# A change to a kernel

A Trainium2 kernel in raw Bass. Each change is traced through the code before it is run; then its result is given, and at the end why.

## The inputs

From the reference program:

~~~python
kernel_name = 'mk_flamingo_gated_d1_seqx_r4_7b5037'
~~~

The reference program's inputs, by name, type and shape:

~~~text
x: float32 [8, 512, 256]
ctx_1024: float32 [8, 512, 256]
g_xattn: float32 [1]
g_ffn: float32 [1]
L0_ffn_qweights: int32 [6, 256, 256]
L0_ffn_scales: float32 [6, 256, 16]
L0_ffn_biases: float32 [6, 256]
L0_ffn_lora_a: float32 [6, 32, 256]
L0_ffn_lora_b: float32 [6, 256, 32]
L0_ffn_ln_gamma: float32 [3, 256]
L0_ffn_ln_beta: float32 [3, 256]
~~~

## The kernel

This version passes the check below. Parts that the changes do not touch are left out, as marked.

~~~python
from contextlib import ExitStack
import numpy as np
import concourse.bass as bass
from concourse import mybir
from concourse.alu_op_type import AluOpType as ALU
F32 = mybir.dt.float32
BF16 = mybir.dt.bfloat16
I32 = mybir.dt.int32
F32R = mybir.dt.float32r
ACT = mybir.ActivationFunctionType
B, S, D = 8, 512, 256
HEADS, HD = 16, 16
P = 128
T = S // P
NF = D // P
C = 64
NC = P // C
HH = HEADS // NF
SLOTS = 2
PAIRS = B // SLOTS
UNITS = SLOTS * T
PAIR_W = 2 * HD
BLOCKS = 3
LORA_ROWS = 3
LAYERS = 2 * BLOCKS
RANK = 32
GROUP = 16
QUERY_TILES = 4
BIAS_ROWS = 65
LN_EPS = 1e-5
LN_PASSES = BLOCKS + 1
C_ID, C_DIAG, C_PICK, C_CAUSAL, C_END = 0, P, 2 * P, 3 * P, 3 * P + C
def build(nc, x_d, ctx_d, gates_d, q_d, scale_d, bias_d, la_d, lbt_d, vec_d, const_d, tab_d, out_d):
    es = ExitStack()
    with es:
        def sb(name, shape, dt=F32):
            return es.enter_context(nc.sbuf_tensor(name, shape, dt))
        def before(name, shape):
            with nc.sbuf_tensor(name, shape, F32) as t:
                return t
        def sem(name):
            return es.enter_context(nc.semaphore(name))
        def per_slot(name):
            return [sem(f"{name}{s}") for s in range(SLOTS)]
        const = sb("const", [P, C_END])
        ident = const[:, C_ID:C_ID + P]
        diag16 = const[:, C_DIAG:C_DIAG + P]
        pick = const[:, C_PICK:C_PICK + P].rearrange("p (c n) -> p c n", c=NC)
        causal = const[:, C_CAUSAL:C_CAUSAL + C]
        tab = sb("tab", [P, T, 4, D])
        vec = sb("vec", [P, 3, BLOCKS, NF])
        gate = sb("gate", [P, 2])
        tanh_gate = sb("tanh_gate", [P, 2])
        minus_half = sb("minus_half", [P, T])
        w1 = sb("w1", [P, BLOCKS, NF, D])
# ... lines 56 to 58 left out
        def weight(l):
            return w1[:, l // 2] if l % 2 == 0 else w2[:, l // 2]
# ... lines 61 to 63 left out
        ctx = sb("ctx", [P, SLOTS, T, D])
        v_chunk = sb("v_chunk", [P, SLOTS, T, HEADS, NC, HD])
        qr = sb("qr", [P, QUERY_TILES, D])
        kr = sb("kr", [P, SLOTS, T, D])
        q_prod = sb("q_prod", [P, 2, 2, D])
        k_prod = sb("k_prod", [P, 2, 2, D])
        qT = sb("qT", [P, SLOTS, NF, S])
        kT = sb("kT", [P, SLOTS, NF, S])
        q_wide = sb("q_wide", [P, SLOTS, NF, HH, S])
        u_exact = sb("u_exact", [P, NF, S])
        bias_h = u_exact[0:BIAS_ROWS].rearrange("p f n -> p (f n)")[:, 0:BLOCKS * D // 2].bitcast(BF16).rearrange(
# ... lines 75 to 92 left out
        state = shared[:, 0:2 * NF * S].rearrange("p (s r f n) -> p s r f n", s=SLOTS, r=4, f=NF)
        sT = shared[:, 2 * NF * S:3 * NF * S].rearrange("p (b h n) -> p b h n", b=2, h=HH)
        u_hi, u_lo = sb("u_hi", [P, NF, S], F32R), sb("u_lo", [P, NF, S], F32R)
        hT = [sb(f"h{s}", [P, NF, S]) for s in range(SLOTS - 1, -1, -1)][::-1]
# ... lines 97 to 100 left out
        la = shared[:, LAYERS * NF * D:(LAYERS * NF + 2) * D].rearrange("p (j o) -> p j o", j=2)
        lbt = shared[:, (LAYERS * NF + 2) * D:(LAYERS * NF + 4) * D].rearrange("p (j o) -> p j o", j=2)
        bank = [es.enter_context(nc.psum_tensor(f"bank{i}", [P, 512], F32)) for i in range(8)]
        const_in, vec_in, gate_in = sem("const_in"), sem("vec_in"), sem("gate_in")
        tab_in = [sem(f"tab_in{i}") for i in range(T // 2)]
        q_in, lora_in, bias_in = sem("q_in"), sem("lora_in"), sem("bias_in")
        scale_in = [sem(f"scale_in{k}") for k in range(NF)]
        x_in, ctx_in, wide_in = per_slot("x_in"), per_slot("ctx_in"), per_slot("wide_in")
        zn_moved = sem("zn_moved")
        v_zero, v_ready, wide_zero, ones_set, half_set = sem("v_zero"), sem("v_ready"), sem("wide_zero"), sem("ones_set"), sem("half_set")
        gate_tanh = sem("gate_tanh")
        bias_rounded, bias_rest, bias_set = sem("bias_rounded"), sem("bias_rest"), sem("bias_set")
        w_deq, w_scaled, lora_ps, w_ready = sem("w_deq"), sem("w_scaled"), sem("lora_ps"), sem("w_ready")
        x_stat, x_sum, x_mean, x_var = sem("x_stat"), sem("x_sum"), sem("x_mean"), sem("x_var")
        x_ve, x_rs, rg_ready = sem("x_ve"), sem("x_rs"), sem("rg_ready")
        q_mul, q_ready, k_mul, k_ready = sem("q_mul"), sem("q_ready"), sem("k_mul"), sem("k_ready")
        q_centred = sem("q_centred")
        t_ps, t_ev = sem("t_ps"), sem("t_ev")
        score_ps, score_ev = sem("score_ps"), sem("score_ev")
        state_ps, state_ev = sem("state_ps"), sem("state_ev")
        intra_ps, intra_ev = sem("intra_ps"), sem("intra_ev")
        tok_ps, x1_ready = sem("tok_ps"), sem("x1_ready")
        ln_st, ln_mv, ln_ve, ln_rs, ln_nb = sem("ln_st"), sem("ln_mv"), sem("ln_ve"), sem("ln_rs"), sem("ln_nb")
        zn_ready = sem("zn_ready")
        h_ps, h_ev_act, h_ev_dve = sem("h_ps"), sem("h_ev_act"), sem("h_ev_dve")
        y1_ps, z_ps, y2_ps, h_res = sem("y1_ps"), sem("z_ps"), sem("y2_ps"), sem("h_res")
        u_gelu = sem("u_gelu")
        u_lo_ready = [sem(f"u_lo_ready{f}") for f in range(NF)]
        w2_round, w2_rest = sem("w2_round"), sem("w2_rest")
        o_ps, o_ev = sem("o_ps"), sem("o_ev")
        x_v = x_d.rearrange("b (t p) d -> b p t d", p=P)
        ctx_v = ctx_d.rearrange("b (t p) d -> b p t d", p=P)
        out_v = out_d.rearrange("b (t p) d -> b p t d", p=P)
        def ln_event(k, s, d):
            return (k * SLOTS + s) * 2 + d
        LN_EVENTS = LN_PASSES * SLOTS * 2
        block = es.enter_context(nc.Block())
        @block.sync
        def _(sp):
            def load_x(p, s):
                sp.dma_start(x[:, s], x_v[SLOTS * p + s]).then_inc(x_in[s], 16)
            def load_ctx(p, s):
                sp.dma_start(ctx[:, s], ctx_v[SLOTS * p + s]).then_inc(ctx_in[s], 16)
            def load_tables(i):
                sp.dma_start(tab[:, 2 * i:2 * i + 2], tab_d[:, 2 * i:2 * i + 2]).then_inc(tab_in[i], 16)
            def spread_queries(p, s):
                sp.wait_ge(t_ev, 2 * UNITS * p + 2 * T * (s + 1))
                for h in range(HH):
                    rows = slice(h * HD, (h + 1) * HD)
                    sp.dma_start(q_wide[rows, s, :, h, :], qT[rows, s]).then_inc(wide_in[s], 16)
            def pair(p, more):
                if more:
                    for s in range(SLOTS):
                        sp.wait_ge(x1_ready, UNITS * p + T * (s + 1))
                        load_x(p + 1, s)
                        load_ctx(p + 1, s)
                    for s in range(SLOTS):
                        spread_queries(p + 1, s)
                for s in range(SLOTS):
                    sp.wait_ge(o_ev, 2 * SLOTS * p + 2 * (s + 1))
                    sp.dma_start(out_v[SLOTS * p + s], zn[:, s]).then_inc(zn_moved, 16)
            load_x(0, 0)
# ... lines 163 to 170 left out
            for k in range(NF):
                sp.dma_start(w_scale[:, k, :],
                             scale_d[k * groups:(k + 1) * groups].unsqueeze(1).broadcast_to([groups, GROUP, LAYERS * D])
                             ).then_inc(scale_in[k], 16)
            for s in range(SLOTS):
                sp.wait_ge(wide_zero, s + 1)
                spread_queries(0, s)
            with sp.Fori(0, PAIRS - 1) as p:
                pair(p, True)
            pair(PAIRS - 1, False)
            sp.wait_ge(zn_moved, 16 + 16 * SLOTS * PAIRS)
        @block.gpsimd
        def _(pool):
            def prepare_k(p, s, t):
                n = UNITS * p + T * s + t
                pool.wait_ge(ctx_in[s], 16 * p + 16)
                pool.tensor_tensor(k_prod[:, t % 2], ctx[:, s, t, :].unsqueeze(1).broadcast_to([P, 2, D]),
                                   tab[:, t, 2:4, :], ALU.mult).then_inc(k_mul, 1)
                pool.wait_ge(k_mul, n + 1)
                pairs = k_prod[:, t % 2].rearrange("p a (i r) -> p a i r", r=2)
                pool.tensor_tensor(kr[:, s, t, :].rearrange("p (i r) -> p i r", r=2), pairs[:, 0],
                                   pairs[:, 1, :, ::-1], ALU.add).then_inc(k_ready, 1)
            def prepare_q(p, s, t):
                n = UNITS * p + T * s + t
                u = T * s + t
                centred = qr[:, u % QUERY_TILES, :]
                pool.wait_ge(q_centred, n - UNITS + 1)
                pool.tensor_tensor(q_prod[:, t % 2], centred.unsqueeze(1).broadcast_to([P, 2, D]),
                                   tab[:, t, 0:2, :], ALU.mult).then_inc(q_mul, 1)
                pool.wait_ge(q_mul, n + 1)
                pairs = q_prod[:, t % 2].rearrange("p a (i r) -> p a i r", r=2)
                pool.tensor_tensor(centred.rearrange("p (i r) -> p i r", r=2), pairs[:, 0],
                                   pairs[:, 1, :, ::-1], ALU.add).then_inc(q_ready, 1)
            def gate_rows(p, s):
                pool.wait_ge(x_ve, SLOTS * p + s + 1)
                pool.tensor_tensor(xrs[:, s, :], xve[:, s, :], minus_half[:, :], ALU.pow).then_inc(x_rs, 1)
                pool.wait_ge(x_rs, SLOTS * p + s + 1)
                pool.tensor_tensor(row_gate[:, s, :], xrs[:, s, :], tanh_gate[:, 0:1].broadcast_to([P, T]),
                                   ALU.mult).then_inc(rg_ready, 1)
            def inverse_std(p, e):
                s, d = e // 2 % SLOTS, e % 2
                n = LN_EVENTS * p + e
                pool.wait_ge(ln_ve, 2 * n + 2)
                pool.tensor_tensor(rs[:, s, d], ve[:, s, d], minus_half[:, 0:2], ALU.pow).then_inc(ln_rs, 1)
                pool.wait_ge(ln_rs, n + 1)
                pool.tensor_tensor(nb[:, s, d], nm[:, s, d], rs[:, s, d], ALU.mult).then_inc(ln_nb, 1)
            def u_rest(p, blk, s):
                n = (BLOCKS * p + blk) * SLOTS + s
                pool.wait_ge(u_gelu, 2 * NF * n + 4)
                pool.tensor_tensor(u_lo[:, 1], u_exact[:, 1], u_hi[:, 1].bitcast(F32),
                                   ALU.subtract).then_inc(u_lo_ready[1], 1)
            def pair(p, more):
                for d in range(2):
                    inverse_std(p, ln_event(0, 0, d))
                for t in range(T - 1) if more else []:
                    prepare_k(p + 1, 0, t)
                for d in range(2):
                    inverse_std(p, ln_event(0, 1, d))
                    if more and d == 0:
                        prepare_k(p + 1, 0, T - 1)
                for blk in range(BLOCKS):
                    for s in range(SLOTS):
                        inverse_std(p, ln_event(blk + 1, s, 0))
                        if s == 1:
                            u_rest(p, blk, 0)
                        elif blk >= 1:
                            u_rest(p, blk - 1, 1)
                        inverse_std(p, ln_event(blk + 1, s, 1))
                        what, slot, t0 = ((prepare_q, 0, 0), (prepare_q, 0, 2), (prepare_k, 1, 0), (prepare_q, 1, 0),
                                          (prepare_k, 1, 2), (prepare_q, 1, 2))[SLOTS * blk + s]
                        for t in (t0, t0 + 1) if more else ():
                            what(p + 1, slot, t)
                for s in range(SLOTS) if more else []:
                    gate_rows(p + 1, s)
            def bias_less_row(j):
                pool.wait_ge(bias_set, j + 2)
                pool.tensor_tensor(bias_f, bias_f, bias_h[:, :, :], ALU.subtract).then_inc(bias_rest, 1)
            pool.memset(minus_half[:, :], -0.5).then_inc(half_set, 1)
            pool.memset(ones[:, :], 1.0).then_inc(ones_set, 1)
            pool.memset(q_wide[:, 0].rearrange("p f h s -> p (f h s)"), 0.0).then_inc(wide_zero, 1)
            for s in range(SLOTS):
                for t in range(T):
# ... lines 253 to 260 left out
            bias_less_row(1)
            pool.memset(q_wide[:, 1].rearrange("p f h s -> p (f h s)"), 0.0).then_inc(wide_zero, 1)
            for b in range(BLOCKS):
                pool.wait_ge(w2_round, b + 1)
                pool.tensor_tensor(w2_lo[:, b], w2[:, b], w2_hi[:, b].bitcast(F32), ALU.subtract).then_inc(w2_rest, 1)
            with pool.Fori(0, PAIRS - 1) as p:
                pair(p, True)
            pair(PAIRS - 1, False)
        @block.scalar
        def _(act):
            act.dma_start(const[:, :], const_d).then_inc(const_in, 16)
            act.dma_start(bias_f, bias_d.partition_broadcast(BIAS_ROWS)).then_inc(bias_in, 16)
            act.dma_start(la[0:LORA_ROWS * RANK], la_d).then_inc(lora_in, 16)
# ... lines 274 to 276 left out
            def normalise(p, e, src):
                s, d = e // 2 % SLOTS, e % 2
                act.wait_ge(ln_nb, LN_EVENTS * p + e + 1)
                for i in range(2):
                    act.activation(zn[:, s, 2 * d + i, :], src(s, d, i), ACT.Identity,
                                   bias=nb[:, s, d, i:i + 1], scale=rs[:, s, d, i:i + 1]).then_inc(zn_ready, 1)
            def from_x1(s, d, i):
                return x1[:, s, 2 * d + i, :]
            def from_y1(s, d, i):
                return bank[2 * s + d][:, i * D:(i + 1) * D]
            def evacuate_intra(p, u):
                act.wait_ge(intra_ps, 2 * UNITS * p + 2 * u + 2)
                if u >= 2:
                    act.wait_ge(tok_ps, UNITS * p + u - 1)
                act.activation(intra[:, u % 2].rearrange("p g n -> p (g n)"), bank[2 + u % 2][:, 0:256],
                               ACT.Copy).then_inc(intra_ev, 1)
            def spread_values(p, s, chunks=range(NC)):
                act.wait_ge(ctx_in[s], 16 * p + 16)
                for c in chunks:
                    rows = slice(c * C, (c + 1) * C)
                    act.activation(v_chunk[rows, s, :, :, c, :].rearrange("p t h e -> p (t h) e"),
                                   ctx[rows, s].rearrange("p t (h e) -> p (t h) e", e=HD),
                                   ACT.Copy).then_inc(v_ready, 1)
            def gelu(p, blk, s):
                n = (BLOCKS * p + blk) * SLOTS + s
                act.wait_ge(z_ps, n + 1)
                for dst in (u_hi, u_exact):
                    for f in range(NF):
                        act.activation(dst[:, f, :], bank[4 + 2 * s + f][:, :], ACT.Gelu,
                                       bias=vec[:, 1, blk, f:f + 1], scale=vec[:, 0, blk, f:f + 1]).then_inc(u_gelu, 1)
            def evacuate_qk(p, u, src):
                s, t = u // T, u % T
                act.wait_ge(t_ps, UNITS * p + u + 1)
                halves = src[:, :].rearrange("p (a n) -> p a n", a=4)
                cols = slice(t * P, (t + 1) * P)
                act.activation(qT[:, s, :, cols], halves[:, 0:NF], ACT.Copy).then_inc(t_ev, 1)
                act.activation(kT[:, s, :, cols], halves[:, NF:2 * NF], ACT.Copy).then_inc(t_ev, 1)
            def centre_queries(p, s, t):
                n = UNITS * p + T * s + t
                act.wait_ge(x_mean, UNITS // 2 * p + T // 2 * s + t // 2 + 1)
                act.wait_ge(t_ps, n + 2 - QUERY_TILES)
                for i in range(t, t + 2):
                    act.activation(qr[:, (T * s + i) % QUERY_TILES, :], x[:, s, i, :], ACT.Identity,
                                   bias=minus_mean[:, s, i:i + 1], scale=1.0).then_inc(q_centred, 1)
            def evacuate_h(p, s, f):
                act.wait_ge(h_ps, 3 * p + (f + 1 if s == 0 else 3))
                act.activation(hT[s][:, f, :], bank[6][:, :], ACT.Copy).then_inc(h_ev_act, 1)
            def pair(p, more):
                for u in range(UNITS):
                    evacuate_intra(p, u)
                    if u == T:
                        act.wait_ge(zn_moved, 16 + 16 * SLOTS * p)
                        for d in range(2):
                            normalise(p, ln_event(0, 0, d), from_x1)
                    if T < u < T + 1 + NF:
                        evacuate_h(p, 0, u - T - 1)
                normalise(p, ln_event(0, 1, 0), from_x1)
                if more:
                    centre_queries(p + 1, 0, 0)
                normalise(p, ln_event(0, 1, 1), from_x1)
                normalise(p, ln_event(1, 0, 0), from_y1)
                evacuate_h(p, 1, 0)
                normalise(p, ln_event(1, 0, 1), from_y1)
                for blk in range(BLOCKS):
                    for s in range(SLOTS):
                        e = SLOTS * blk + s
                        gelu(p, blk, s)
                        if blk + s < BLOCKS:
                            normalise(p, ln_event(blk + 1 + s, 1 - s, 0), from_y1)
                            if more and e in (0, 2, 3):
                                centre_queries(p + 1, *{0: (0, 2), 2: (1, 0), 3: (1, 2)}[e])
                            if more and e in (1, 4):
                                spread_values(p + 1, 0, range(e // 4, e // 4 + 1))
                            normalise(p, ln_event(blk + 1 + s, 1 - s, 1), from_y1)
                        if more and e in (1, 2):
                            for j in range(2):
                                evacuate_qk(p + 1, 2 * (e - 1) + j, bank[4 + 2 * s + j])
                for u in range(T, UNITS) if more else []:
                    evacuate_qk(p + 1, u, bank[u % 2])
                    if u == T + 1:
                        spread_values(p + 1, 1)
            act.wait_ge(const_in, 16)
            act.activation(v_chunk[:, :, :, :, :, :].rearrange("p s t h c e -> p (s t h c) e"),
                           const[:, 0:HD].unsqueeze(1).broadcast_to([P, SLOTS * T * HEADS * NC, HD]),
                           ACT.Copy, scale=0.0).then_inc(v_zero, 1)
            act.wait_ge(gate_in, 16)
            act.activation(tanh_gate[:, :], gate[:, :], ACT.Tanh).then_inc(gate_tanh, 1)
            act.wait_ge(v_zero, 1)
            spread_values(0, 0)
            def bias_part(j):
                act.activation(bias_h[:, :, :], bias_f, ACT.Copy).then_inc(bias_rounded, 1)
                act.wait_ge(bias_rounded, j + 1)
                act.activation(bias_rows[32 * j:32 * j + 1], bias_h[32 * j:32 * j + 1], ACT.Copy).then_inc(bias_set, 1)
            act.wait_ge(bias_in, 16)
            act.wait_ge(bias_set, 1)
            for u in range(UNITS):
                evacuate_qk(0, u, bank[6 + u % 2])
                if u == 1:
                    bias_part(0)
                if u == T - 1:
                    act.wait_ge(q_in, 16)
                    act.wait_ge(zn_moved, 16)
                    for l in range(LAYERS):
                        src = q_int[:, 2 * l:2 * l + 2, :] if l < 4 else q_int2[:, 2 * l - 8:2 * l - 6, :]
                        act.activation(weight(l), src, ACT.Copy, bias=-1.0, scale=1.0 / 7.5).then_inc(w_deq, 1)
                if u == T + 1:
                    act.wait_ge(bias_rest, 1)
                    bias_part(1)
            spread_values(0, 1)
            act.wait_ge(bias_rest, 2)
            bias_part(2)
            act.wait_ge(w_ready, LAYERS)
            act.wait_ge(bias_set, 4)
            for b in range(BLOCKS):
                act.activation(w2_hi[:, b], w2[:, b], ACT.Copy).then_inc(w2_round, 1)
            act.wait_ge(vec_in, 16)
            with act.Fori(0, PAIRS - 1) as p:
                pair(p, True)
            pair(PAIRS - 1, False)
        @block.vector
        def _(dve):
            def x_statistics(p, s, t):
                n = UNITS * p + T * s + t
                m = UNITS // 2 * p + T // 2 * s + t // 2
                two = slice(t, t + 2)
                dve.wait_ge(x_in[s], 16 * p + 16)
                for i in range(t, t + 2):
                    dve.bn_stats(xstat[:, s, i, :], x[:, s, i, :]).then_inc(x_stat, 1)
                dve.wait_ge(x_stat, n + 2)
                dve.tensor_tensor(xsum[:, s, two], xstat[:, s, two, 1], xstat[:, s, two, 4],
                                  ALU.add).then_inc(x_sum, 1)
# ... lines 408 to 421 left out
            def prepare_first_q(s, t):
                dve.wait_ge(x_mean, T // 2 * s + t // 2 + 1)
                for i in range(t, t + 2):
                    dve.scalar_tensor_tensor(q_prod[:, i % 2], x[:, s, i, :].unsqueeze(1).broadcast_to([P, 2, D]),
                                             minus_mean[:, s, i:i + 1], tab[:, i, 0:2, :], ALU.add,
                                             ALU.mult).then_inc(q_mul, 1)
# ... lines 428 to 451 left out
            def x1_statistics(p, u):
                dve.wait_ge(x1_ready, UNITS * p + u + 1)
                statistics(p, ln_event(0, u // T, u % T // 2), lambda s, d, i: x1[:, s, 2 * d + i, :],
                           range(u % 2, u % 2 + 1))
            def y1_statistics(p, blk, s, halves=range(2)):
                for d in halves:
                    dve.wait_ge(y1_ps, ((BLOCKS * p + blk) * SLOTS + s) * 2 + d + 1)
                    statistics(p, ln_event(blk + 1, s, d), lambda s, d, i: bank[2 * s + d][:, i * D:(i + 1) * D])
            def evacuate_scores(p, i):
                dve.wait_ge(score_ps, 2 * UNITS * p + i + 1)
                if i >= 2:
                    dve.wait_ge(intra_ps, 2 * UNITS * p + i - 1)
                dve.tensor_tensor(sT[:, i % 2], bank[i % 2][:, :].rearrange("p (h n) -> p h n", h=HH),
                                  causal.unsqueeze(1).broadcast_to([P, HH, C]), ALU.mult).then_inc(score_ev, 1)
            def evacuate_state(p, s, k):
                n = (NC * T - 1) * (SLOTS * p + s) + k
                dve.wait_ge(state_ps, n + 1)
                u_read = T * s + (k - 3) // NC
                if k >= 3:
                    dve.wait_ge(tok_ps, UNITS * p + u_read + 1)
                quarters = [P, NF, P // PAIR_W, PAIR_W]
                dve.tensor_tensor(
                    state[:, s, (k + 1) % 4].rearrange("p f (j n) -> p f j n", n=PAIR_W),
                    bank[6 + s][:, 0:NF * PAIR_W].rearrange("p (f n) -> p f n", f=NF).unsqueeze(2).broadcast_to(quarters),
                    diag16.rearrange("p (j n) -> p j n", n=PAIR_W).unsqueeze(1).broadcast_to(quarters),
                    ALU.mult).then_inc(state_ev, 1)
            def residual_x1(p, u):
                s, t = u // T, u % T
                dve.wait_ge(tok_ps, UNITS * p + u + 1)
                dve.scalar_tensor_tensor(x1[:, s, t, :], bank[4 + u % 2][:, 0:256], row_gate[:, s, t:t + 1],
                                         x[:, s, t, :], ALU.mult, ALU.add).then_inc(x1_ready, 1)
            def evacuate_h(p):
                dve.wait_ge(h_ps, 3 * p + 3)
                dve.tensor_copy(hT[1][:, 1, :], bank[7][:, :]).then_inc(h_ev_dve, 1)
            def u_rest(p, blk, s, f=0):
                n = (BLOCKS * p + blk) * SLOTS + s
                dve.wait_ge(u_gelu, 2 * NF * n + NF + f + 1)
                dve.tensor_tensor(u_lo[:, f], u_exact[:, f], u_hi[:, f].bitcast(F32),
                                  ALU.subtract).then_inc(u_lo_ready[f], 1)
            def residual_h(p, blk, s):
                n = (BLOCKS * p + blk) * SLOTS + s
                for f in range(NF):
                    dve.wait_ge(y2_ps, NF * n + f + 1)
                    dve.scalar_tensor_tensor(hT[s][:, f, :], bank[2 * s + f][:, :], vec[:, 2, blk, f:f + 1],
                                             hT[s][:, f, :], ALU.add, ALU.add).then_inc(h_res, 1)
            def output(p, s):
                for d in range(2):
                    dve.wait_ge(o_ps, (SLOTS * p + s) * 2 + d + 1)
                    dve.scalar_tensor_tensor(zn[:, s, 2 * d:2 * d + 2, :].rearrange("p t d -> p (t d)"),
                                             bank[4 + 2 * s + d][:, :], tanh_gate[:, 1:2],
                                             x1[:, s, 2 * d:2 * d + 2, :].rearrange("p t d -> p (t d)"),
                                             ALU.mult, ALU.add).then_inc(o_ev, 1)
            def pair(p, more):
                dve.wait_ge(rg_ready, SLOTS * (p + 1))
                for i in range(2 * UNITS):
                    u, f = i // 2, i % 2
                    evacuate_scores(p, i)
                    if i >= 1 and (i - 1) % (NC * T) < NC * T - 1:
                        evacuate_state(p, (i - 1) // (NC * T), (i - 1) % (NC * T))
                    if f == 1 and u >= 1:
                        residual_x1(p, u - 1)
                        x1_statistics(p, u - 1)
                if more:
                    x_statistics(p + 1, 0, 0)
                residual_x1(p, UNITS - 1)
                x1_statistics(p, UNITS - 1)
                y1_statistics(p, 0, 0)
                evacuate_h(p)
                if more:
                    x_statistics(p + 1, 0, 2)
                for blk in range(BLOCKS):
                    for s in range(SLOTS):
                        if blk + s < BLOCKS:
                            y1_statistics(p, blk + s, 1 - s, range(0, 1))
                            u_rest(p, blk, s)
                            y1_statistics(p, blk + s, 1 - s, range(1, 2))
                        else:
                            for f in range(NF):
                                u_rest(p, blk, s, f)
                            output(p, 0)
                        residual_h(p, blk, s)
                        if more and (blk, s) in ((0, 0), (0, 1)):
                            x_statistics(p + 1, 1, 2 * s)
                output(p, 1)
# ... lines 536 to 555 left out
            with dve.Fori(0, PAIRS - 1) as p:
                pair(p, True)
            pair(PAIRS - 1, False)
        @block.tensor
        def _(pe):
            def transpose_qk(p, u, dst):
                s, t = u // T, u % T
                pe.wait_ge(q_ready, UNITS * p + u + 1)
                pe.wait_ge(k_ready, UNITS * p + u + 1)
                for a, src in enumerate((qr[:, u % QUERY_TILES], kr[:, s, t])):
                    for f in range(NF):
                        col = (a * NF + f) * P
                        last = pe.transpose(dst[:, col:col + P], src[:, f * P:(f + 1) * P], ident)
                last.then_inc(t_ps, 1)
            def scores(p, i):
                u, f = i // 2, i % 2
                s, t = u // T, u % T
                if u % T == 0 and f == 0:
                    pe.wait_ge(wide_in[s], 16 * HH * (p + 1))
                    pe.wait_ge(t_ev, 2 * UNITS * (p + 1))
                    pe.wait_ge(v_ready, NC * (SLOTS * p + s + 1))
                    pe.wait_ge(ctx_in[s], 16 * (p + 1))
                if i >= 2:
                    pe.wait_ge(score_ev, 2 * UNITS * p + i - 1)
                for c in range(NC):
                    cols = slice(t * P + c * C, t * P + (c + 1) * C)
                    last = pe.matmul(bank[i % 2][c * C:(c + 1) * C, :], kT[:, s, f, cols], q_wide[:, s, f, :, cols],
                                     start=True, stop=True)
                last.then_inc(score_ps, 1)
            def update_state(p, s, k):
                t, c = k // NC, k % NC
                n = (NC * T - 1) * (SLOTS * p + s) + k
                if k >= 1:
                    pe.wait_ge(state_ev, n)
                elif s == 0:
                    pe.wait_ge(t_ev, 2 * UNITS * (p + 1))
                for f in range(NF):
                    for j in range(P // PAIR_W):
                        heads = slice(HH * f + 2 * j, HH * f + 2 * j + 2)
                        cols = slice(PAIR_W * j, PAIR_W * (j + 1))
                        last = pe.matmul(bank[6 + s][cols, f * PAIR_W:(f + 1) * PAIR_W],
                                         kr[:, s, t, f * P + PAIR_W * j:f * P + PAIR_W * (j + 1)],
                                         v_chunk[:, s, t, heads, c, :],
                                         start=(k == 0 and f == 0), stop=(k == NC * T - 2), skip_group_check=True)
                last.then_inc(state_ps, 1)
            def intra_chunk(p, i):
                u, f = i // 2, i % 2
                s, t = u // T, u % T
                pe.wait_ge(score_ev, 2 * UNITS * p + i + 1)
                if f == 0 and u >= 2:
                    pe.wait_ge(intra_ev, UNITS * p + u - 1)
                for h in range(HH):
                    head = HH * f + h
                    j, g = head % 4, head // 4
                    last = pe.matmul(bank[2 + u % 2][32 * j:32 * (j + 1), g * C:(g + 1) * C],
                                     v_chunk[:, s, t, head].rearrange("p c e -> p (c e)"), sT[:, i % 2, h, :],
                                     start=True, stop=True)
                last.then_inc(intra_ps, 1)
            def to_tokens(p, u):
                s, t = u // T, u % T
                pe.wait_ge(intra_ev, UNITS * p + u + 1)
                if u >= 2:
                    pe.wait_ge(x1_ready, UNITS * p + u - 1)
                k = min(NC * t, NC * T - 2)
                pe.wait_ge(state_ev, (NC * T - 1) * (SLOTS * p + s) + k + 1)
                out = bank[4 + u % 2]
                for c in range(NC):
                    chunk = NC * t + c
                    rows = slice(c * C, (c + 1) * C)
                    first = True
                    if chunk > 0:
                        for f in range(NF):
                            pe.matmul(out[rows, f * P:(f + 1) * P], qT[:, s, f, chunk * C:(chunk + 1) * C],
                                      state[:, s, chunk % 4, f, :], start=first, stop=False, skip_group_check=True)
                            first = False
                    for g in range(HEADS // 4):
                        last = pe.matmul(out[rows, g * C:(g + 1) * C], intra[:, u % 2, g, :], pick[:, c, :],
                                         start=first, stop=True, skip_group_check=True)
                        first = False
                last.then_inc(tok_ps, 1)
            def transpose_half(dst, s, f):
                for t in range(T):
                    last = pe.transpose(dst[:, t * P:(t + 1) * P], zn[:, s, t, f * P:(f + 1) * P], ident)
                return last
            def h_to_features(p):
                pe.wait_ge(zn_ready, 2 * LN_EVENTS * p + 2 * ln_event(0, 1, 1) + 2)
                pe.wait_ge(h_ev_act, 3 * p + NF)
                for f in range(NF):
                    last = transpose_half(bank[6 + f], 1, f)
                last.then_inc(h_ps, 1)
            def h_half_to_features(p, f):
                if f == 0:
                    pe.wait_ge(zn_ready, 2 * LN_EVENTS * p + 2 * ln_event(0, 0, 1) + 2)
                else:
                    pe.wait_ge(h_ev_act, 3 * p + f)
                transpose_half(bank[6], 0, f).then_inc(h_ps, 1)
            def linear1_head(p, blk, s, t):
                n = (BLOCKS * p + blk) * SLOTS + s
                if t == 0 and blk == 0:
                    pe.wait_ge(h_ev_act, 3 * p + NF + s)
                    if s == 1:
                        pe.wait_ge(h_ev_dve, p + 1)
                elif blk > 0 and t % 2 == 0:
                    pe.wait_ge(h_res, NF * (n - SLOTS) + 1 + t // 2)
                if blk == 0 and s == 0 and t == 0:
                    pe.wait_ge(bias_set, 4)
                    pe.wait_ge(ones_set, 1)
                out = bank[2 * s + t // 2][:, (t % 2) * D:(t % 2 + 1) * D]
                pe.matmul(out, ones[:, :], bias_rows[:, blk, :], start=(t % 2 == 0), stop=False, skip_group_check=True)
                pe.matmul(out, hT[s][:, 0, t * P:(t + 1) * P], w1[:, blk, 0, :], start=False, stop=False,
                          skip_group_check=True)
            def linear1_tail(p, blk, s, t):
                n = (BLOCKS * p + blk) * SLOTS + s
                if blk > 0 and t == 0:
                    pe.wait_ge(h_res, NF * (n - SLOTS) + 2)
                out = bank[2 * s + t // 2][:, (t % 2) * D:(t % 2 + 1) * D]
                last = pe.matmul(out, hT[s][:, 1, t * P:(t + 1) * P], w1[:, blk, 1, :], start=False, stop=True,
                                 skip_group_check=True)
                if t % 2 == 1:
                    last.then_inc(y1_ps, 1)
            def linear1(p, blk, s, tiles=range(T)):
                for t in tiles:
                    linear1_head(p, blk, s, t)
                    linear1_tail(p, blk, s, t)
            def z_to_features(p, blk, s, d, more):
                pe.wait_ge(zn_ready, 2 * LN_EVENTS * p + 2 * ln_event(blk + 1, s, d) + 2)
                e = SLOTS * blk + s
                if more and d == 0 and e in (3, 4):
                    pe.wait_ge(t_ev, 2 * UNITS * (p + 1) + 4 * (e - 3) + 4)
                for f in range(NF):
                    for t in range(2 * d, 2 * d + 2):
                        last = pe.transpose(bank[4 + 2 * s + f][:, t * P:(t + 1) * P],
                                            zn[:, s, t, f * P:(f + 1) * P], ident)
                if d == 1:
                    last.then_inc(z_ps, 1)
            def linear2(p, blk, s):
                n = (BLOCKS * p + blk) * SLOTS + s
                if blk == 0 and s == 0:
                    pe.wait_ge(w2_rest, BLOCKS)
                pe.wait_ge(u_gelu, 2 * NF * n + NF)
                for f in range(NF):
                    for i, (w, k) in enumerate((w, k) for k in range(NF) for w in (w2_hi, w2_lo)):
                        pe.matmul(bank[2 * s + f][:, :], w[:, blk, k, f * P:(f + 1) * P], u_hi[:, k, :],
                                  start=(i == 0), stop=False)
                for f in range(NF):
                    for k in range(NF):
                        if f == 0:
                            pe.wait_ge(u_lo_ready[k], n + 1)
                        last = pe.matmul(bank[2 * s + f][:, :], w2_hi[:, blk, k, f * P:(f + 1) * P], u_lo[:, k, :],
                                         start=False, stop=(k == NF - 1))
                    last.then_inc(y2_ps, 1)
            def h_to_tokens(p, s):
                n = (BLOCKS * p + BLOCKS - 1) * SLOTS + s
                for f in range(NF):
                    pe.wait_ge(h_res, NF * n + f + 1)
                    for t in range(T):
                        col = (t % 2) * D + f * P
                        last = pe.transpose(bank[4 + 2 * s + t // 2][:, col:col + P],
                                            hT[s][:, f, t * P:(t + 1) * P], ident)
                        if f == NF - 1 and t % 2 == 1:
                            last.then_inc(o_ps, 1)
            def transpose_next(p, s, free, turn):
                for j in range(2):
                    u = T * s + 2 * turn + j
                    if s == 1 and turn == 1:
                        pe.wait_ge(t_ev, 2 * UNITS * (p + 1) + 2 * (u - 2) + 2)
                    transpose_qk(p + 1, u, bank[free + j])
            def pair(p, more):
                for i in range(2 * UNITS):
                    u, f = i // 2, i % 2
                    scores(p, i)
                    if i >= 1:
                        intra_chunk(p, i - 1)
                        if (i - 1) % (NC * T) < NC * T - 1:
                            update_state(p, (i - 1) // (NC * T), (i - 1) % (NC * T))
                    if f == 0 and T + 2 <= u < T + 2 + NF:
                        h_half_to_features(p, u - T - 2)
                    if f == 1 and u >= 1:
                        to_tokens(p, u - 1)
                intra_chunk(p, 2 * UNITS - 1)
                to_tokens(p, UNITS - 1)
                linear1(p, 0, 0)
                h_to_features(p)
                for blk in range(BLOCKS):
                    for s in range(SLOTS):
                        other = blk + s < BLOCKS
                        z_to_features(p, blk, s, 0, more)
                        for t in range(2) if other else []:
                            linear1_head(p, blk + s, 1 - s, t)
                        z_to_features(p, blk, s, 1, more)
                        if other:
                            for t in range(2):
                                linear1_tail(p, blk + s, 1 - s, t)
                            linear1(p, blk + s, 1 - s, range(2, T))
                        else:
                            h_to_tokens(p, 0)
                            if more:
                                transpose_next(p, 1, 0, 0)
                        linear2(p, blk, s)
                        e = SLOTS * blk + s
                        if more and e in (1, 2):
                            transpose_next(p, 0, 4 + 2 * s, e - 1)
                if more:
                    transpose_next(p, 1, 0, 1)
                h_to_tokens(p, 1)
            def lora_product(l):
                rows = slice(RANK * (l % LORA_ROWS), RANK * (l % LORA_ROWS + 1))
                for k in range(NF):
                    last = pe.matmul(bank[l][:, k * D:(k + 1) * D], la[rows, l // LORA_ROWS, k * P:(k + 1) * P],
                                     lbt[rows, l // LORA_ROWS, :], start=True, stop=True)
                last.then_inc(lora_ps, 1)
            pe.wait_ge(const_in, 16)
            pe.wait_ge(lora_in, 32)
            for u in range(UNITS):
                if u >= 2:
                    pe.wait_ge(t_ev, 2 * u - 2)
                transpose_qk(0, u, bank[6 + u % 2])
                if u == 1 or u == 3:
                    for l in range(LAYERS // 2 * (u // 2), LAYERS // 2 * (u // 2 + 1)):
                        lora_product(l)
            pe.wait_ge(w_ready, LAYERS)
            with pe.Fori(0, PAIRS - 1) as p:
                pair(p, True)
            pair(PAIRS - 1, False)
def constants():
# ... lines 781 to 784 left out
    base = ((np.arange(0, HD, 2, dtype=f) + f(0.4 * HD)) / f(1.4 * HD)).astype(np.float64)
    scale = base[None, :] ** (pos.astype(np.float64) / 512.0)[:, None]
    inv_freq = (1.0 / 10000.0 ** (np.arange(HD // 2, dtype=f) / f(HD // 2))).astype(f)
    angle = (pos[:, None] * inv_freq[None, :]).astype(f).astype(np.float64)
    decay = gamma[None, :] ** (pos.astype(np.float64) - S // 2)[:, None]
    def table(trig, sign, scl, dec):
        return dec[:, :, None, None] * (trig * scl)[:, None, :, None] * np.array(sign)[None, None, None, :]
    tabs = [table(np.cos(angle), [1, 1], scale, decay), table(np.sin(angle), [1, -1], scale, decay),
            table(np.cos(angle), [1, 1], 1 / scale, 1 / decay), table(np.sin(angle), [1, -1], 1 / scale, 1 / decay)]
    tab = np.stack([a.reshape(T, P, D) for a in tabs], axis=2).transpose(1, 0, 2, 3)
    i = np.arange(P)
    const = np.zeros((P, C_END), f)
    const[:, C_ID:C_ID + P] = np.eye(P)
    const[:, C_DIAG:C_DIAG + P] = i[:, None] // HD == i[None, :] // HD
    for c in range(NC):
        for j in range(4):
            for e in range(HD):
                const[32 * j + HD * c + e, C_PICK + c * C + HD * j + e] = 1
    const[:, C_CAUSAL:C_CAUSAL + C] = np.arange(C)[None, :] >= i[:, None] % C
    return const, np.ascontiguousarray(tab.astype(f))
def kernel(x, ctx_1024, g_xattn, g_ffn, L0_ffn_qweights, L0_ffn_scales, L0_ffn_biases, L0_ffn_lora_a, L0_ffn_lora_b,
           L0_ffn_ln_gamma, L0_ffn_ln_beta):
    import concourse.bacc as bacc
    from concourse.bass_utils import run_bass_kernel_spmd
    def c(a):
        return np.ascontiguousarray(a)
    def rows_below(a):
        return c(a.reshape(-1, LORA_ROWS, RANK, D).transpose(1, 2, 0, 3).reshape(LORA_ROWS * RANK, -1, D))
    const, tab = constants()
    q, biases = np.asarray(L0_ffn_qweights), np.asarray(L0_ffn_biases)
    vec = np.stack([np.asarray(L0_ffn_ln_gamma), np.asarray(L0_ffn_ln_beta), biases[1::2]])
    arrays = {
# ... lines 817 to 823 left out
        "vectors": c(vec.reshape(3, BLOCKS, NF, P).transpose(3, 0, 1, 2)),
        "const": const, "tables": tab,
    }
    nc = bacc.Bacc("TRN2", target_bir_lowering=False, num_devices=1)
    args = [nc.dram_tensor(f"in_{k}", a.shape, mybir.dt.from_np(a.dtype), kind="ExternalInput").ap()
            for k, a in arrays.items()]
    out = nc.dram_tensor("out", (B, S, D), F32, kind="ExternalOutput").ap()
# ... lines 831 to 834 left out
~~~

## The check

Each version is built for the chip and then run in the instruction-level simulator with its race detector on. The run must end, and the outputs must be finite and agree with the reference within bounds. A version can fail by a data race, a semaphore race, a deadlock, NaN or inf, wrong values, a read of memory that it has not written, or a refusal by the build. The simulator fills memory that was never written with NaN and refuses most reads of bytes that still belong to an earlier tile.

## Change 1, to the kernel above

~~~diff
--- before.py
+++ after.py
@@ -15,6 +15,7 @@
 NF = D // P
 C = 64
 NC = P // C
+KEYS = 32
 HH = HEADS // NF
 SLOTS = 2
 PAIRS = B // SLOTS
@@ -116,7 +117,7 @@
         q_mul, q_ready, k_mul, k_ready = sem("q_mul"), sem("q_ready"), sem("k_mul"), sem("k_ready")
         q_centred = sem("q_centred")
         t_ps, t_ev = sem("t_ps"), sem("t_ev")
-        score_ps, score_ev = sem("score_ps"), sem("score_ev")
+        score_ps, score_ev, scores_zero = sem("score_ps"), sem("score_ev"), sem("scores_zero")
         state_ps, state_ev = sem("state_ps"), sem("state_ev")
         intra_ps, intra_ev = sem("intra_ps"), sem("intra_ev")
         tok_ps, x1_ready = sem("tok_ps"), sem("x1_ready")
@@ -318,6 +319,13 @@
                 for i in range(t, t + 2):
                     act.activation(qr[:, (T * s + i) % QUERY_TILES, :], x[:, s, i, :], ACT.Identity,
                                    bias=minus_mean[:, s, i:i + 1], scale=1.0).then_inc(q_centred, 1)
+            def zero_scores():
+                for b in range(2):
+                    for c in range(NC):
+                        rows = slice(c * C + KEYS, (c + 1) * C)
+                        act.activation(bank[b][rows, :].rearrange("p (h n) -> p h n", h=HH)[:, :, 0:KEYS],
+                                       const[rows, 0:KEYS].unsqueeze(1).broadcast_to([KEYS, HH, KEYS]),
+                                       ACT.Copy, scale=0.0).then_inc(scores_zero, 1)
             def evacuate_h(p, s, f):
                 act.wait_ge(h_ps, 3 * p + (f + 1 if s == 0 else 3))
                 act.activation(hT[s][:, f, :], bank[6][:, :], ACT.Copy).then_inc(h_ev_act, 1)
@@ -352,9 +360,11 @@
                             for j in range(2):
                                 evacuate_qk(p + 1, 2 * (e - 1) + j, bank[4 + 2 * s + j])
                 for u in range(T, UNITS) if more else []:
-                    evacuate_qk(p + 1, u, bank[u % 2])
+                    evacuate_qk(p + 1, u, bank[(0, 6)[(u - T) // 2] + u % 2])
                     if u == T + 1:
-                        spread_values(p + 1, 1)
+                        zero_scores()
+                if more:
+                    spread_values(p + 1, 1)
             act.wait_ge(const_in, 16)
             act.activation(v_chunk[:, :, :, :, :, :].rearrange("p s t h c e -> p (s t h c) e"),
                            const[:, 0:HD].unsqueeze(1).broadcast_to([P, SLOTS * T * HEADS * NC, HD]),
@@ -386,6 +396,7 @@
             act.wait_ge(bias_rest, 2)
             bias_part(2)
             act.wait_ge(w_ready, LAYERS)
+            zero_scores()
             act.wait_ge(bias_set, 4)
             for b in range(BLOCKS):
                 act.activation(w2_hi[:, b], w2[:, b], ACT.Copy).then_inc(w2_round, 1)
@@ -498,7 +509,7 @@
                 for d in range(2):
                     dve.wait_ge(o_ps, (SLOTS * p + s) * 2 + d + 1)
                     dve.scalar_tensor_tensor(zn[:, s, 2 * d:2 * d + 2, :].rearrange("p t d -> p (t d)"),
-                                             bank[4 + 2 * s + d][:, :], tanh_gate[:, 1:2],
+                                             bank[4 + d][:, :], tanh_gate[:, 1:2],
                                              x1[:, s, 2 * d:2 * d + 2, :].rearrange("p t d -> p (t d)"),
                                              ALU.mult, ALU.add).then_inc(o_ev, 1)
             def pair(p, more):
@@ -571,16 +582,21 @@
                 u, f = i // 2, i % 2
                 s, t = u // T, u % T
                 if u % T == 0 and f == 0:
+                    if s == 0:
+                        pe.wait_ge(scores_zero, 2 * NC * (p + 1))
                     pe.wait_ge(wide_in[s], 16 * HH * (p + 1))
                     pe.wait_ge(t_ev, 2 * UNITS * (p + 1))
                     pe.wait_ge(v_ready, NC * (SLOTS * p + s + 1))
                     pe.wait_ge(ctx_in[s], 16 * (p + 1))
                 if i >= 2:
                     pe.wait_ge(score_ev, 2 * UNITS * p + i - 1)
+                out = bank[i % 2][:, :].rearrange("p (h n) -> p h n", h=HH)
                 for c in range(NC):
-                    cols = slice(t * P + c * C, t * P + (c + 1) * C)
-                    last = pe.matmul(bank[i % 2][c * C:(c + 1) * C, :], kT[:, s, f, cols], q_wide[:, s, f, :, cols],
-                                     start=True, stop=True)
+                    for late in range(C // KEYS):
+                        key, end = t * P + c * C + late * KEYS, t * P + (c + 1) * C
+                        rows = slice(c * C + late * KEYS, c * C + (late + 1) * KEYS)
+                        last = pe.matmul(out[rows, :, late * KEYS:C], kT[:, s, f, key:key + KEYS],
+                                         q_wide[:, s, f, :, key:end], start=True, stop=True)
                 last.then_inc(score_ps, 1)
             def update_state(p, s, k):
                 t, c = k // NC, k % NC
@@ -706,19 +722,19 @@
                     last.then_inc(y2_ps, 1)
             def h_to_tokens(p, s):
                 n = (BLOCKS * p + BLOCKS - 1) * SLOTS + s
+                if s == 1:
+                    pe.wait_ge(o_ev, 2 * SLOTS * p + 2)
                 for f in range(NF):
                     pe.wait_ge(h_res, NF * n + f + 1)
                     for t in range(T):
                         col = (t % 2) * D + f * P
-                        last = pe.transpose(bank[4 + 2 * s + t // 2][:, col:col + P],
+                        last = pe.transpose(bank[4 + t // 2][:, col:col + P],
                                             hT[s][:, f, t * P:(t + 1) * P], ident)
                         if f == NF - 1 and t % 2 == 1:
                             last.then_inc(o_ps, 1)
             def transpose_next(p, s, free, turn):
                 for j in range(2):
                     u = T * s + 2 * turn + j
-                    if s == 1 and turn == 1:
-                        pe.wait_ge(t_ev, 2 * UNITS * (p + 1) + 2 * (u - 2) + 2)
                     transpose_qk(p + 1, u, bank[free + j])
             def pair(p, more):
                 for i in range(2 * UNITS):
@@ -756,7 +772,7 @@
                         if more and e in (1, 2):
                             transpose_next(p, 0, 4 + 2 * s, e - 1)
                 if more:
-                    transpose_next(p, 1, 0, 1)
+                    transpose_next(p, 1, 6, 1)
                 h_to_tokens(p, 1)
             def lora_product(l):
                 rows = slice(RANK * (l % LORA_ROWS), RANK * (l % LORA_ROWS + 1))
~~~

### Trace

1. Hunks in order.
- `KEYS = 32`: new constant.
- `scores_zero`: new semaphore.
- `zero_scores()` on ACT: four activations into banks 0 and 1, partitions 32-63 and 96-127, columns 0:32 of each head; input `const`; four increments.
- ACT `pair`: u = 4..7 evacuate from banks 0, 1, 6, 7; `zero_scores()` follows u = 5; `spread_values(p + 1, 1)` moves behind u = 7.
- ACT prologue: `zero_scores()` after `w_ready`.
- DVE `output`: reads `bank[4 + d]` for both slots.
- PE `scores`: wait on `scores_zero`; four matmuls per call.
- PE `h_to_tokens`: banks 4 and 5 for both slots, with an `o_ev` wait for s = 1.
- PE `transpose_next`: `t_ev` wait removed; turn 1 of slot 1 goes to banks 6 and 7.

2. Shapes in `scores`. HH = 8, so `out` is [128, 8, 64].
- late = 0, c = 0: rows 0:32, columns 0:64, stationary [128, 32], moving [128, 8, 64], N = 512, one bank.
- late = 1, c = 0: rows 32:64, `out[rows, :, 32:64]`, keys key..key+32 with key = t*128+32, moving `q_wide[..., key:end]` [128, 8, 32], N = 256.
- c = 1: the same at rows 64:96 and 96:128.
Query column n of the output is query c*64+n in both cases. Output starts 0/32/64/96 with 32 columns are legal column tiles. No two of the four share a quadrant, so no `start=True` touches another's bits.

3. Which cells does no matmul write? Rows 32-63 and 96-127, n in 0..31. `evacuate_scores` still reads the full bank and multiplies by `causal`, which is `n >= i % C`. There i % 64 >= 32 and n < 32, so the mask is 0. Any finite content gives 0; NaN would survive. Late = 0 keeps n = 0..63, so the needed triangle is complete.

4. Do the zeros survive a pair's scores? Sixteen calls alternate banks 0 and 1. The PSUM page of the Trainium skill states that a `first_mm` matmul clears bits, not data, and that unwritten bytes stay readable. No other instruction touches banks 0 and 1 before `linear1(p, 0, 0)`, which follows the last `intra_chunk` and its wait `score_ev >= 16p+16`. That orders the last DVE reads before the overwrite.

5. Operands of `zero_scores`. The output is [32, 8, 32] F32 in PSUM; the input is `const[rows, 0:KEYS]` broadcast to [32, 8, 32] in SBUF. The row count C - KEYS is 32, equal to KEYS. ACT may write four-byte elements to PSUM. The input holds identity entries, finite and times 0.0, and `const_in` is waited for by ACT at its start.

6. Counts. Each call adds 2*NC = 4. Prologue: 4; `Fori` trips p = 0, 1, 2 bring 8, 12, 16. PE waits 4, 8, 12, 16 for p = 0..3. The last pair makes none and needs none. Only ACT increments, so the wait has one source.

7. Is the prologue write safe? `lora_product` wrote banks 0 and 1. The DVE evacuation is in left-out lines; the printed ACT line `act.wait_ge(w_ready, LAYERS)` precedes the call, and PE uses that same count before its own reuse of bank 0. PE now waits at scores for 4 as well; ACT's path to it needs nothing from PE after `w_ready`, so no cycle arises.

8. Is the loop write safe? PE in e = 5 does `h_to_tokens(p, 0)`, whose waits on `h_res` cover `residual_h(p, 2, 0)` reading banks 0 and 1. Then `transpose_next(p, 1, 0, 0)` writes u = 4, 5 into banks 0, 1. ACT waits `t_ps` for each, copies them, then zeroes. PE goes on to banks 2/3 (`linear2`), 6/7 and 4/5, and its next access to 0/1 is scores, behind `scores_zero`. ACT's earlier reads of the same banks precede its writes on a strict FIFO queue, with two other activations between the bank 1 read and its write. No other engine is in the bank.

9. Evacuation sources: `(0,6)[(u-4)//2] + u % 2` gives 0, 1, 6, 7 for u = 4, 5, 6, 7. PE uses `bank[free + j]`: 0, 1 and then 6, 7. They match.

10. With the `t_ev` wait gone, are banks 6 and 7 free for u = 6, 7? Their last use is `z_to_features(p, 2, 1)`, read by `gelu(p, 2, 1)` four times. `linear2`'s first wait, 4n+2, covers only the `u_hi` pair. Are the two `u_exact` reads covered? DVE `u_rest` waits 4n+3 for f = 0 and 4n+4 for f = 1; for (2, 1) DVE makes both, since `other` is false. `linear2` waits `u_lo_ready[0]` and `[1]` at n+1 before its end, and the transposes follow. All four reads are finished. The removed wait guarded banks 0 and 1 only, which turn 1 no longer writes.

11. Who reuses 6 and 7 next? `update_state(p+1, 0, 0)` writes bank 6, after scores' `t_ev >= 16(p+2)`. Pair 0's prologue gives 16 and each pair adds 16, so the value includes u = 7's `kT` copy. Bank 7 for s = 1 stands behind the same wait.

12. Banks 4 and 5 now hold both slots' tokens. `h_to_tokens(p, 1)` waits `o_ev >= 4p+2`; `output(p, 0)` adds 2 on top of 4p. For p = 0 this is 2, for p = 3 it is 14. DVE runs `output(p, 0)` before `residual_h(p, 2, 1)` and needs `o_ps` 4p+1 and 4p+2, which PE raised before `linear2`. No circular wait. `output(p, 1)` waits 4p+3 and 4p+4 and reads `bank[4 + d]`, matching `bank[4 + t // 2]`.

13. Could the next pair's `to_tokens(p+1, 0)` overwrite bank 4 while `output(p, 1)` reads it? It has no `x1_ready` wait for u < 2. It does wait for `state_ev` of pair p+1, and `intra_chunk` waits for `score_ev` of that pair; both come from DVE instructions queued behind `output(p, 1)`, and DVE is strict FIFO, with the DRAIN keeping a later op from starting until the pipe empties. Bank 5 is reached still later. Ordered.

14. `spread_values(p+1, 1)` is later by two evacuations and the zeroing. PE needs it at scores for slot 1 through `v_ready >= 2*(2(p+1)+2)`; ACT reaches it without needing that pair's scores. Transposes u = 6, 7 need only `q_ready` and `k_ready`, with query centring already issued during e = 3. `v_chunk[:, 1]` is written later than before, so its old readers remain finished.

15. Weighing: the riskiest access is DVE's read of cells that only `zero_scores` writes, closed by `pe.wait_ge(scores_zero, 2 * NC * (p + 1))` and the bits-not-data rule. Next is the reuse of banks 6/7, closed by the `u_lo_ready` waits, and of 4/5, closed by `o_ev` and DVE order. No fault was found; the forecast is that the version passes.

Verdict before the run: it passes the check (chance of passing: 88 in 100).

### Result

The version failed with a data race.

~~~text
RaceCondition: Single-core race (core 0)
WRITE(bank0) without proper synchronization with prior op READ(bank0) which is Activation instruction #133, but this WRITE is only synchronized with Activation instructions through #128.
Prior Instruction I-964 : ACT Activation wait:S[t_ps]>=R[Activation_tmp_961] out=[dt.float32@qT_set+1024:[[2048, 128], [512, 2], [1, 128]]] in=[dt.float32@bank0_set:[[512, 128], [1, 256]], 0, 1, 0] func=ActivationFunctionType.Copy  update:S[t_ev]++1
Current Instruction I-971 : ACT Activation out=[dt.float32@bank0_set+16384:[[512, 32], [64, 8], [1, 32]]] in=[dt.float32@const_set+14336:[[448, 32], [0, 8], [1, 32]], 0, 0, 0] func=ActivationFunctionType.Copy  update:S[scores_zero]++1
~~~

## Trying a fix

The message says that Activation I-971, a write of bank0 that raises scores_zero, is not ordered after Activation #133, I-964, which reads bank0 columns 0 to 255; the write knows Activation instructions only through #128. I-964 writes `qT` at offset 1024, so it is the query half of `evacuate_qk(p + 1, 4, bank[0])`. ACT then issues the key half, both copies of u = 5 and `zero_scores()`, whose first output starts at partition 32 (16384 / 512). The added loop call set this off: no wait there covers completion of ACT's own reads, and queue order is not enough. A repair must wait for both bank 0 and both bank 1 copies. They end at `t_ev` 16(p + 1) + 12. The prologue call needs none, since its copies read banks 6 and 7.

~~~diff
--- before.py
+++ after.py
@@ -363,4 +363,5 @@
                     evacuate_qk(p + 1, u, bank[(0, 6)[(u - T) // 2] + u % 2])
                     if u == T + 1:
+                        act.wait_ge(t_ev, 2 * UNITS * (p + 1) + 2 * (u + 1))
                         zero_scores()
                 if more:
~~~

For u = 5 the wait is 16(p + 1) + 12: 16 per finished set of tiles plus two for each of u = 0 to 5. All those increments come from ACT instructions already issued, so the wait can end without PE and orders both banks' reads before all four writes. The main remaining risk is a second fault in the moved banks 4 to 7, where the printed `u_lo_ready`, `o_ev` and `score_ev` waits appear sufficient. Chance of passing: 88 in 100.

The patched version passed the check.

The run confirms that waiting for `t_ev` at 28, for p = 0, clears the reported race; the patched version was not run on a chip. The patch cures the fault and keeps the whole change. The run tested all hunks together, and no other printed place needs this wait.

## Why change 1 failed

The deciding rule comes from the run: queue order does not order an ACT activation's write after an earlier ACT activation's read of the same bytes for the checker. The write needs a wait that covers the read's completion, or an explicit drain of that engine between the two. The wait can be on the read's own increment, on an increment of a later compute instruction of that engine, or a chain through another engine that waited for one of these. The `t_ps` wait in `evacuate_qk` proves that PE has written, not that the copy behind that wait has finished reading. Before the change ACT wrote neither bank 0 nor bank 1 in the printed code; PE overwrote them behind the `t_ev` waits in `transpose_next` and `scores`.

Harm on a chip was not tried and is unclear: two activations lie between each bank's last read and its first zeroing write.

The trace in hindsight. Step 8 went wrong. It listed the right pair, then closed it with "ACT's earlier reads of the same banks precede its writes on a strict FIFO queue, with two other activations between". That took issue order for completion order. The ScalarE page of the Trainium skill measures an overlap of about 93 ns between back-to-back ACTIVATEs. The printed code showed the gap: `bias_part` waits on `bias_rounded` between two ACT instructions, and `prepare_k` waits on its own `k_mul`, while `zero_scores()` had no wait on `t_ev`.

Step 13 leaned on DRAIN as an ordering; the VectorE page of the Trainium skill calls it a start-to-start gap and not a fence for data. Its conclusion drew no objection from the checker in the patched version. What carries it is a chain of DVE completion increments (`score_ev`, `state_ev`) that PE waits for, all issued after `output(p, 1)`. The counts in steps 6, 9, 11 and 12 hold.

To carry over. When a change makes an engine write memory that the same engine has read, look for a wait that covers the completion of that read, directly or through a chain, with the count worked out, or for an explicit drain between the two. A queue described as FIFO, or a few instructions in between, does not satisfy this checker.
